# A change to a kernel

A Trainium2 kernel in raw Bass. Each change is traced through the code before it is run; then its result is given, and at the end why.

## The inputs

From the reference program:

~~~python
kernel_name = 'mk_xattn_ffn_d1_seqx_r8_7a9b1c'
~~~

The reference program's inputs, by name, type and shape:

~~~text
x: float32 [8, 56, 128]
ctx_768: float32 [8, 1500, 96]
L0_xattn_w_q: float32 [128, 1024]
L0_xattn_w_k: float32 [96, 1024]
L0_xattn_w_v: float32 [96, 1024]
L0_xattn_w_out: float32 [1024, 128]
L0_xattn_b_out: float32 [128]
L0_ffn_rhs: float32 [128, 128]
~~~

## The kernel

This version passes the check below. Parts that the changes do not touch are left out, as marked.

~~~python
from contextlib import ExitStack
import concourse.bass as bass
from concourse import mybir
F32 = mybir.dt.float32
F16 = mybir.dt.float16
BF16 = mybir.dt.bfloat16
ALU = mybir.AluOpType
ACT = mybir.ActivationFunctionType
AX = mybir.AxisListType
B, Q, D = 8, 56, 128
KV, DC = 1500, 96
H, DH = 16, 64
KP = 125
NT = KV // KP
ROWS = H * Q
HALF = ROWS // 2
NR = ROWS // 128
NC = 3
TC = NT // NC
CW = KV // NC
CN = 2 * DC + 1
PAIR = 2 * Q
NP = B // 2
HG = H // 2
LAG = 2
NPB = 4
G_UP = 16.0
G_DOWN = DH ** -0.5 / G_UP
EPS = 1e-5
QMAX = 127.0
ROUND = 1.5 * 2.0 ** 23
NFFN = 10
TILES = [(j, h) for j in range(NT) for h in (0, 1)]
LO_DVE = [(j, h) for j, h in TILES if h == 0 and j % 3 != 1]
LO_DVE_LAST = [(j, h) for j, h in TILES if h == 0 or j % 2 == 1]
PREP_HEAD = [(0, 0, "ct", 0), (0, 1, "ct", 1), (1, 0, "ct", 2), (1, 1, "g", 0), (2, 0, "g", 1)]
UT = [(4, 0, "ut", 0), (4, 1, "ut", 1)]
RHS = [(4, 0, "rhs", 0), (6, 0, "rhs", 1)]
OUT = [(5, 0, "out", 0), (5, 2, "out", 1), (10, 1, "ft", 0), (11, 0, "fm", 0)]
MAX_AT = [(3, 0), (3, 1), (3, 2), (4, 2), (5, 1), (5, 2), (6, 0), (6, 1), (6, 2), (7, 0), (7, 1),
          (7, 2), (8, 0), (8, 1), (8, 2), (9, 0), (9, 1), (9, 2), (10, 0), (10, 1), (10, 2)]
MAXES = [(j, a, "max", m) for m, (j, a) in enumerate(MAX_AT)]
MROW = [(11, 1, "mrow", 0), (11, 2, "mrow", 1)]
EIGHT_HEADS = [slice(0, 8, 2), slice(1, 8, 2), slice(8, H, 2), slice(9, H, 2)]
G_BANKS = [-1, 2, 3, 0]
M_BANKS = [0, 3, 1, -1]
def in_order(*lists):
    return [(what, m, j, a) for j, a, _, what, m in
            sorted((j, a, n, what, m) for n, l in enumerate(lists) for j, a, what, m in l)]
PREP = [(what, m, 0, 0) for l in (PREP_HEAD, MAXES, MROW) for _, _, what, m in l]
FIRST = in_order(RHS, PREP_HEAD, MAXES, MROW)
ODD = in_order(UT, PREP_HEAD, MAXES, MROW)
EVEN = in_order(OUT, UT, PREP_HEAD, MAXES, MROW)
LAST = in_order(UT)
TAIL = [("ut", 0, 0, 0), ("ut", 1, 0, 0), ("out", 0, 0, 0), ("out", 1, 0, 0), ("ft", 0, 0, 0), ("fm", 0, 0, 0)]
assert all(len(s) % 2 == 0 for s in (PREP, FIRST, ODD, EVEN, LAST, TAIL))
def uses(schedule, bank):
    return (len(schedule) + 1 - bank) // 2
class Step:
    def __init__(self, t0, schedule, i=None):
        self.t0, self.i, self.schedule = t0, i, schedule
        self.odd = t0 % 2
    def times(self, per, more=0):
        fixed = per * self.t0 + more
        return fixed if self.i is None else self.i * (2 * per) + fixed
    def pairs(self, per, more=0):
        fixed = per * ((self.t0 - 1) // 2) + more
        return fixed if self.i is None else self.i * per + fixed
    def freed(self, k):
        bank = k % 2
        fixed = uses(PREP, bank) + k // 2
        if self.t0 > 0:
            fixed += uses(FIRST, bank)
        if self.i is not None:
            if not self.odd:
                fixed += uses(ODD, bank)
            return self.i * (uses(ODD, bank) + uses(EVEN, bank)) + fixed
        if self.t0 > 0:
            fixed += 3 * (uses(ODD, bank) + uses(EVEN, bank))
        if self.t0 > B - 1:
            fixed += uses(LAST, bank)
        return fixed
class Prologue(Step):
    def __init__(self):
        super().__init__(-1, PREP)
        self.odd = 1
    def freed(self, k):
        return k // 2
def low_parts(batch):
    by_dve = LO_DVE_LAST if batch == B - 1 else LO_DVE
    return by_dve, [jh for jh in TILES if jh not in by_dve]
def at_least(eng, sem, value):
    if not isinstance(value, int) or value > 0:
        eng.wait_ge(sem, value)
def run_steps(eng, step):
    step(Step(0, FIRST))
    with eng.Fori(0, (B - 2) // 2) as i:
        step(Step(1, ODD, i))
        step(Step(2, EVEN, i))
    step(Step(B - 1, LAST))
def at(schedule, j, place):
    return [(k, what, m) for k, (what, m, jj, a) in enumerate(schedule) if (jj, a) == (j, place)]
def build(nc, x, ctx_kv, w_q, w_k, w_v, w_out, b_out, rhs, out):
    with ExitStack() as stack:
        def sb(name, shape, dt):
            return stack.enter_context(nc.sbuf_tensor(name, shape, dt))
        def psum(name, shape, dt):
            return stack.enter_context(nc.psum_tensor(name, shape, dt))
        def sem(name):
            return stack.enter_context(nc.semaphore(name))
        scores = psum("scores", [128, 2, 512], F32)
        side = psum("side", [128, 2, 512], F32)
        pc = psum("pc", [128, 4, 512], F32)
        ident = sb("ident", [128, 128], F32)
        ident16 = sb("ident16", [128, 128], F16)
        ones = sb("ones", [128, PAIR], F32)
        minus_half = sb("minus_half", [128, NP], F32)
        wq = sb("wq", [D, H * DH], F32)
        wk = sb("wk", [DC, H * DH], F32)
        wv = sb("wv", [DC, H * DH], F32)
        wo = sb("wo", [128, H // 2, D], F32)
        wqT = sb("wqT", [128, H // 2, D], F32)
        wkT = sb("wkT", [128, H // 2, DC], F32)
        wvT = sb("wvT", [128, H // 2, DC], F32)
        G_hi = sb("G_hi", [D, H, DC], F16)
        G_lo = sb("G_lo", [D, H, DC], F16)
        M = sb("M", [DC, H, D], F32)
        bias = sb("bias", [PAIR, D], F32)
        rhs_in = sb("rhs_in", [D, D], F32)
        rhsT_q = sb("rhsT_q", [D, D], F32)
# ... lines 131 to 135 left out
        x_in = sb("x_in", [PAIR, NP, D], F32)
# ... lines 137 to 150 left out
        maxes = sb("maxes", [128, NR, NC], F32)
        neg_max = sb("neg_max", [128, NR], F16)
# ... lines 153 to 173 left out
        x_loaded, x_rest_loaded = sem("x_loaded"), sem("x_rest_loaded")
        wq_loaded, wk_loaded = sem("wq_loaded"), sem("wk_loaded")
        wv_loaded, wo_loaded, rhs_loaded = sem("wv_loaded"), sem("wo_loaded"), sem("rhs_loaded")
        bias_loaded = sem("bias_loaded")
        c_loaded = [sem("c_loaded_even"), sem("c_loaded_odd")]
        out_stored = sem("out_stored")
        const_ready = sem("const_ready")
        w_full = sem("w_full")
        w_act, w_dve = sem("w_act"), sem("w_dve")
        G_hi_done, G_lo_done = sem("G_hi_done"), sem("G_lo_done")
        ln_step, ln_rstd, xn_done = sem("ln_step"), sem("ln_rstd"), sem("xn_done")
        xnT_full, xnT_hi_done, xnT_lo_done = sem("xnT_full"), sem("xnT_hi_done"), sem("xnT_lo_done")
        rhs_step = sem("rhs_step")
        const_step, late_const = sem("const_step"), sem("late_const")
# ... lines 188 to 195 left out
        side_free = [sem("side0_free"), sem("side1_free")]
        exp_done = sem("exp_done")
        ct_hi_done, g_hi_done = sem("ct_hi_done"), sem("g_hi_done")
# ... lines 199 to 204 left out
        neg_max_done = sem("neg_max_done")
# ... lines 206 to 210 left out
        x_dram = x.rearrange("(n two) q d -> (two q) n d", two=2)
        out_dram = out.rearrange("(n two) q d -> n (two q) d", two=2)
        @block.sync
        def _(sp):
            sp.dma_start(x_in[:, 0], x_dram[:, 0]).then_inc(x_loaded, 16)
            sp.dma_start(wk[:, :], w_k).then_inc(wk_loaded, 16)
            sp.dma_start(c32[:, 0], c_dram[0]).then_inc(c_loaded[0], 16)
            sp.dma_start(x_in[:, 1:NP], x_dram[:, 1:NP]).then_inc(x_rest_loaded, 16)
            sp.dma_start(wv[:, :], w_v).then_inc(wv_loaded, 16)
            sp.dma_start(c32[:, 1], c_dram[1]).then_inc(c_loaded[1], 16)
            sp.dma_start(rhs_in[:, :], rhs).then_inc(rhs_loaded, 16)
            for b in range(2, B):
                sp.wait_ge(ct_full, NC * (b - 1))
                sp.wait_ge(c_lo_done, b - 1)
                sp.dma_start(c32[:, b % 2], c_dram[b]).then_inc(c_loaded[b % 2], 16)
                if b >= 5 and b % 2 == 1:
                    p = (b - 5) // 2
                    sp.wait_ge(y_done, p + 1)
                    sp.dma_start(out_dram[p], y[:, p, :]).then_inc(out_stored, 16)
            for p in range(2, NP):
                sp.wait_ge(y_done, p + 1)
                sp.dma_start(out_dram[p], y[:, p, :]).then_inc(out_stored, 16)
            sp.wait_ge(out_stored, 16 * NP)
        @block.tensor
        def _(pe):
            def side_bank(s, k):
                at_least(pe, side_free[k % 2], s.freed(k))
                return side[:, k % 2]
            def transpose_c(s, k, c):
                n2 = (s.t0 + 1) % 2
                if c == 0:
                    at_least(pe, c_loaded[n2], s.times(8, 24 if not n2 else 16))
                bank = side_bank(s, k)
                for jj in range(TC):
                    mm = pe.transpose(bank[0:DC, jj * KP:(jj + 1) * KP], c32[:, n2, c * TC + jj],
                                      ident[0:KP, 0:KP])
                mm.then_inc(ct_full, 1)
            def make_g(s, k, half):
                bank = side_bank(s, k)
                first = s.times(Q, Q)
                cols = slice(first, first + Q) if s.i is None else bass.ds(first, Q)
                for h in range(HG):
                    part, head = bank[0:DC, h * Q:(h + 1) * Q], half * HG + h
                    pe.matmul(part, G_hi[:, head, :], xnT_hi[:, cols], start=True, stop=False)
                    pe.matmul(part, G_hi[:, head, :], xnT_lo[:, cols], start=False, stop=False)
                    mm = pe.matmul(part, G_lo[:, head, :], xnT_hi[:, cols], start=False, stop=True)
                mm.then_inc(g_full, 1)
            def first_pass(s, k, m):
                n2 = (s.t0 + 1) % 2
                r, c = m // NC, m % NC
                if m == 0:
                    pe.wait_ge(ct_hi_done, s.times(NC, 2 * NC))
                    pe.wait_ge(g_hi_done, s.times(2, 4))
                bank = side_bank(s, k)
                pe.matmul(bank[:, 0:CW], g_hi[:, n2, r * 128:(r + 1) * 128],
                          cT_hi[0:DC, n2, c * CW:(c + 1) * CW], start=True, stop=True).then_inc(max_full, 1)
            def turn_max(s, k, m):
                bank = side_bank(s, k)
                if m == 0:
                    pe.wait_ge(neg_max_done, s.times(1, 2))
                for r in range(4 * m, min(4 * m + 4, NR)):
                    mm = pe.matmul(bank[DC:DC + 1, (r % 4) * 128:(r % 4 + 1) * 128], neg_max[:, r:r + 1],
                                   ident16[:, :], start=True, stop=True)
                mm.then_inc(mrow_full, 1)
            def turn_u(s, k, m):
                bank = side_bank(s, k)
                if m == 0:
                    pe.wait_ge(u_done, s.times(1))
                for r in range(4 * m, min(4 * m + 4, NR)):
                    mm = pe.transpose(bank[0:DC, (r % 4) * 128:(r % 4 + 1) * 128], u[:, r, :], ident[:, :])
                mm.then_inc(ut_full, 1)
            def project_out(s, k, m):
                bank = side_bank(s, k)
                pe.wait_ge(side_free[(k + 1) % 2], s.freed(k + 1))
                for h in range(HG):
                    mm = pe.matmul(bank[0:PAIR, 0:D], uT[:, m * HG + h].rearrange("c b q -> c (b q)"),
                                   M[:, m * HG + h, :], start=(h == 0), stop=(h == HG - 1))
                mm.then_inc(out_full, 1)
            def turn_q(s, k, m):
                bank = side_bank(s, k)
                pe.wait_ge(ffn_step, s.pairs(NFFN, NFFN))
                pe.transpose(bank[:, 0:PAIR // 2].bitcast(F16), q_i[:, :],
                             ident16[0:PAIR, 0:PAIR]).then_inc(ft_full, 1)
            def linear(s, k, m):
                bank = side_bank(s, k)
                kt = [kk for kk, use in enumerate(s.schedule) if use[0] == "ft"][0]
                pe.wait_ge(side_free[kt % 2], s.freed(kt + 2))
                pe.matmul(bank[0:PAIR, 0:D], q_iT[:, :], rhs_i[:, :], start=True, stop=True)\
                    .then_inc(fm_full, 1)
            def rhs_work(s, k, m):
                bank = side_bank(s, k)
                if m == 0:
                    pe.wait_ge(rhs_loaded, 16)
                    pe.transpose(bank[:, 0:D], rhs_in[:, :], ident[:, :]).then_inc(rhs_full, 1)
                else:
                    pe.wait_ge(rhs_step, 6)
# ... lines 307 to 309 left out
            WORK = {"ct": transpose_c, "g": make_g, "max": first_pass, "mrow": turn_max, "ut": turn_u,
                    "out": project_out, "ft": turn_q, "fm": linear, "rhs": rhs_work}
            def side_work(s, j, place):
                for k, what, m in at(s.schedule, j, place):
                    WORK[what](s, k, m)
            def second_pass(s, j, half):
                b2 = s.t0 % 2
                kv = slice(j * KP, (j + 1) * KP)
                cols = slice(half * HALF, (half + 1) * HALF)
                if j == 0:
                    pe.wait_ge(side_free[half], s.freed(half))
                at_least(pe, exp_done, s.times(2 * NT, 2 * j + half - 1))
                bank = scores[0:KP, half, 0:HALF]
                pe.matmul(bank, cT_hi[:, b2, kv], g_lo[:, b2, cols], start=True, stop=False)
                pe.matmul(bank, cT_lo[:, b2, kv], g_hi[:, b2, cols], start=False, stop=False)
                pe.matmul(bank, cT_hi[0:DC, b2, kv], g_hi[:, b2, cols], start=False, stop=True)\
                    .then_inc(scores_full, 1)
            def p_times_c(s, j, t0_off=0):
# ... lines 328 to 335 left out
                for r in range(NR):
# ... lines 337 to 340 left out
                    mm = pe.matmul(acc[:, 0:DC + 1], prob_lo[:, j % NPB, rows], cn[:, b2, j, 0:DC + 1],
                                   start=False, stop=(j == NT - 1), skip_group_check=True)
                mm.then_inc(pc_done, 1)
            def step(s):
                for j in range(NT):
                    side_work(s, j, 0)
                    second_pass(s, j, 0)
                    side_work(s, j, 1)
                    second_pass(s, j, 1)
                    side_work(s, j, 2)
                    if j >= LAG:
                        p_times_c(s, j - LAG)
                    elif s.t0 > 0:
                        p_times_c(s, NT - LAG + j, -1)
            def turn_weights(w, bank, rows, block, i):
                return pe.transpose(bank[:, i * rows:(i + 1) * rows], w[:, block * 128:(block + 1) * 128],
                                    ident[0:rows, 0:rows])
            def turn_x(p):
                pe.wait_ge(xn_done, p + 1)
                bank = scores[:, 0] if p == 0 else pc[:, 2]
                return pe.transpose(bank[:, p * PAIR:(p + 1) * PAIR], xn[:, p, :], ident[0:PAIR, 0:PAIR])
            def by_eight(banks, parts):
                each = [scores[parts, 1] if b < 0 else pc[parts, b] for b in banks]
                return [each[0:2], each[2:4]]
            def head_product(banks, h, left, right, width):
                i, part = h % 8 // 2, slice(DH * (h % 2), DH * (h % 2) + DH)
                mm = pe.matmul(banks[h // 8][h % 2][:, i * width:(i + 1) * width], left[part, h // 2, :],
                               right[part, h // 2, :], start=True, stop=True)
                if i == 3:
                    mm.then_inc(w_full, 1)
            pro = Prologue()
            pe.wait_ge(const_ready, 1)
            pe.wait_ge(wk_loaded, 16)
            for half in range(2):
                for i in range(4):
                    mm = turn_weights(wk, pc[:, 2 + half], DC, 4 * half + i, i)
                mm.then_inc(w_full, 1)
            pe.wait_ge(wq_loaded, 16)
            for half in range(2):
                for i in range(4):
                    mm = turn_weights(wq, pc[:, half], D, 4 * half + i, i)
                mm.then_inc(w_full, 1)
            turn_x(0).then_inc(xnT_full, 1)
            for k in range(2):
                transpose_c(pro, k, k)
            pe.wait_ge(w_act, 2)
            pe.wait_ge(w_dve, 2)
            g_banks = by_eight(G_BANKS, slice(0, 128))
            for h in range(H):
                head_product(g_banks, h, wqT, wkT, DC)
            transpose_c(pro, 2, 2)
            pe.wait_ge(xnT_lo_done, 1)
            for half in range(2):
                pe.wait_ge(G_lo_done, 2 * half + 2)
                make_g(pro, 3 + half, half)
            pe.wait_ge(wv_loaded, 16)
            for half, bank in enumerate([pc[:, 1], scores[:, 0]]):
                for i in range(4):
                    mm = turn_weights(wv, bank, DC, 4 * half + i, i)
                mm.then_inc(w_full, 1)
            m_banks = by_eight(M_BANKS, slice(0, DC))
            for m in range(NR * NC):
                first_pass(pro, 5 + m, m)
                if m == 1:
                    for p in range(1, NP):
                        mm = turn_x(p)
                    mm.then_inc(xnT_full, 1)
                if 3 <= m < 3 + H:
                    if m == 3:
                        pe.wait_ge(w_act, 4)
                        pe.wait_ge(wo_loaded, 16)
                    head_product(m_banks, m - 3, wvT, wo, D)
            pe.wait_ge(late_const, 5)
            turn_max(pro, 26, 0)
            turn_max(pro, 27, 1)
            pe.wait_ge(w_act, 8)
            pe.wait_ge(xnT_lo_done, 2)
            run_steps(pe, step)
            s = Step(B, TAIL)
            for j in range(NT - LAG, NT):
                p_times_c(s, j, -1)
            for k, (what, m, _, _) in enumerate(TAIL):
                WORK[what](s, k, m)
        @block.scalar
        def _(act):
            act.dma_start(wq[:, :], w_q).then_inc(wq_loaded, 16)
            act.dma_start(wo[:, :, :], w_out.rearrange("(b p) n -> p b n", p=128)).then_inc(wo_loaded, 16)
            act.dma_start(bias[:, :], b_out.rearrange("(a n) -> a n", a=1).to_broadcast([PAIR, D]))\
                .then_inc(bias_loaded, 16)
            def ct_hi(s, k, c):
                act.wait_ge(ct_full, s.times(NC, NC + c + 1))
                act.activation(cT_hi[0:DC, (s.t0 + 1) % 2, c * CW:(c + 1) * CW], side[0:DC, k % 2, 0:CW],
                               ACT.Copy).then_inc(ct_hi_done, 1)
            def g_hi_half(s, k, half):
                act.wait_ge(g_full, s.times(2, 2 + half + 1))
                act.activation(g_hi[:, (s.t0 + 1) % 2, half * HALF:(half + 1) * HALF],
                               side[0:DC, k % 2, 0:HALF], ACT.Copy, scale=G_DOWN).then_inc(g_hi_done, 1)
            def max_row(s, k, m):
                if m == 0:
                    act.wait_ge(mrow_full, s.times(2, 2 + m + 1))
                    act.activation(g_lo[DC:DC + 1, (s.t0 + 1) % 2, 0:512], side[DC:DC + 1, k % 2, 0:512],
                                   ACT.Copy).then_inc(side_free[k % 2], 1)
            def u_turned(s, k, m):
                act.wait_ge(ut_full, s.times(2, -2 + m + 1))
# ... lines 445 to 460 left out
            WORK = {"ct": ct_hi, "g": g_hi_half, "mrow": max_row, "ut": u_turned, "rhs": rhs_out}
            def side_work(s, j, place):
                for k, what, m in at(s.schedule, j, place):
                    if what in WORK:
                        WORK[what](s, k, m)
            def exp_half(s, j, half):
                act.wait_ge(scores_full, s.times(2 * NT, 2 * j + half + 1))
                at_least(act, pc_done, s.times(NT, j - NPB + 1))
                act.activation(prob[:, j % NPB, half * HALF:(half + 1) * HALF], scores[0:KP, half, 0:HALF],
                               ACT.Exp).then_inc(exp_done, 1)
            def split_c(s):
                n2 = (s.t0 + 1) % 2
                at_least(act, c_loaded[n2], s.times(8, 24 if not n2 else 16))
                at_least(act, pc_done, s.times(NT))
                act.activation(cn[:, n2, :, 0:DC], c32[:, n2], ACT.Copy).then_inc(c_hi_done, 1)
            def step(s):
                for j in range(NT):
                    side_work(s, j, 0)
                    exp_half(s, j, 0)
                    side_work(s, j, 1)
                    exp_half(s, j, 1)
                    side_work(s, j, 2)
                    if j == 2 and s.t0 < B - 1:
                        split_c(s)
            def copy_weights(full, to, bank, rows):
                act.wait_ge(w_full, full)
                act.activation(to.rearrange("p a c -> p (a c)"), bank[:, 0:4 * rows], ACT.Copy).then_inc(w_act, 1)
            def copy_g(full, heads, bank):
                act.wait_ge(w_full, full)
                act.activation(G_hi[:, heads, :], bank[:, 0:4 * DC].rearrange("p (h c) -> p h c", h=4),
                               ACT.Copy, scale=G_UP).then_inc(G_hi_done, 1)
            def copy_xnT(full, bank, cols):
                act.wait_ge(xnT_full, full)
                act.activation(xnT_hi[:, cols], bank[:, cols], ACT.Copy).then_inc(xnT_hi_done, 1)
            pro = Prologue()
            copy_weights(1, wkT[:, 0:4, :], pc[:, 2], DC)
            copy_weights(3, wqT[:, 0:4, :], pc[:, 0], D)
            copy_xnT(1, scores[:, 0], slice(0, PAIR))
            ct_hi(pro, 0, 0)
            ct_hi(pro, 1, 1)
            for n, bank in enumerate(G_BANKS):
                copy_g(5 + n, EIGHT_HEADS[n], (scores[:, 1] if bank < 0 else pc[:, bank]))
            ct_hi(pro, 2, 2)
            for half in range(2):
                g_hi_half(pro, 3 + half, half)
            copy_weights(9, wvT[:, 0:4, :], pc[:, 1], DC)
            copy_weights(10, wvT[:, 4:8, :], scores[:, 0], DC)
            split_c(pro)
            copy_xnT(2, pc[:, 2], slice(PAIR, B * Q))
            for n, bank in enumerate(M_BANKS):
                act.wait_ge(w_full, 11 + n)
                source = scores[0:DC, 1] if bank < 0 else pc[0:DC, bank]
                act.activation(M[:, EIGHT_HEADS[n], :],
                               source[:, 0:4 * D].rearrange("p (h c) -> p h c", h=4), ACT.Copy)\
                    .then_inc(w_act, 1)
            max_row(pro, 26, 0)
            run_steps(act, step)
            s = Step(B, TAIL)
            for m in range(2):
                u_turned(s, m, m)
        @block.vector
        def _(dve):
            def ct_lo(s, k, c):
                n2 = (s.t0 + 1) % 2
                cols = slice(c * CW, (c + 1) * CW)
                dve.wait_ge(ct_hi_done, s.times(NC, NC + c + 1))
                dve.tensor_tensor(cT_lo[:, n2, cols], side[0:DC, k % 2, 0:CW], cT_hi[0:DC, n2, cols],
                                  ALU.subtract).then_inc(side_free[k % 2], 1)
            def g_lo_half(s, k, half):
                n2 = (s.t0 + 1) % 2
                cols = slice(half * HALF, (half + 1) * HALF)
                dve.wait_ge(g_hi_done, s.times(2, 2 + half + 1))
                dve.scalar_tensor_tensor(out=g_lo[0:DC, n2, cols], in0=side[0:DC, k % 2, 0:HALF],
                                         scalar=G_DOWN, in1=g_hi[:, n2, cols], op0=ALU.mult,
                                         op1=ALU.subtract).then_inc(side_free[k % 2], 1)
            def max_row(s, k, m):
                if m == 1:
                    dve.wait_ge(mrow_full, s.times(2, 2 + m + 1))
                    dve.tensor_copy(g_lo[DC:DC + 1, (s.t0 + 1) % 2, 512:ROWS],
                                    side[DC:DC + 1, k % 2, 0:ROWS - 512]).then_inc(side_free[k % 2], 1)
            def chunk_max(s, k, m):
                dve.wait_ge(max_full, s.times(NR * NC, NR * NC + m + 1))
                dve.tensor_reduce(maxes[:, m // NC, m % NC:m % NC + 1], side[:, k % 2, 0:CW], AX.X,
                                  ALU.max).then_inc(side_free[k % 2], 1)
                if m == NR * NC - 1:
                    dve.wait_ge(side_free[k % 2], s.freed(k + 2))
                    at_least(dve, mrow_full, s.times(2, 2))
                    dve.tensor_reduce(neg_max[:, :], maxes[:, :, :], AX.X, ALU.max,
                                      negate=True).then_inc(neg_max_done, 1)
            def take_u(s):
                dve.wait_ge(pc_done, s.times(NT))
                parts = [(slice(0, 4), pc[:, 0:4, 0:CN]), (slice(4, NR), pc[:, 0:NR - 4, CN:2 * CN])]
                for rows, acc in parts:
                    dve.reciprocal(rsum[:, rows], acc[:, :, DC]).then_inc(rsum_done, 1)
                for n, (rows, acc) in enumerate(parts):
                    dve.wait_ge(rsum_done, s.times(2, -2 + n + 1))
                    count = rows.stop - rows.start
                    dve.tensor_tensor(u_part[:, rows, :], acc,
                                      rsum[:, rows].rearrange("p (r a) -> p r a", a=1).to_broadcast([128, count, CN]),
                                      ALU.mult).then_inc(u_part_done, 1)
            def finish_x1(s, k, m):
                dve.wait_ge(out_full, s.pairs(2, m + 1))
                if m == 0:
# ... lines 564 to 567 left out
                    dve.tensor_tensor(x1_part[:, :], side[0:PAIR, k % 2, 0:D], resid, ALU.add)\
                        .then_inc(side_free[k % 2], 1)
                    return
                k0 = [kk for kk, use in enumerate(s.schedule) if use[0] == "out"][0]
                dve.wait_ge(side_free[k0 % 2], s.freed(k0 + 2))
                dve.tensor_tensor(x1[:, :], side[0:PAIR, k % 2, 0:D], x1_part[:, :], ALU.add)\
                    .then_inc(side_free[k % 2], 1)
                dve.wait_ge(side_free[k % 2], s.freed(k + 2))
                dve.bn_stats(st2[:, :], x1[:, :]).then_inc(ffn_step, 1)
            def row_moments(s):
                dve.bn_aggr(mv2[:, :], st2[:, :]).then_inc(ffn_step, 1)
                dve.wait_ge(ffn_step, s.pairs(NFFN, 2))
                dve.tensor_scalar(ve2[:, :], mv2[:, 1:2], EPS, None, ALU.add).then_inc(ffn_step, 1)
            def normalise(s):
                dve.wait_ge(rstd2_done, s.pairs(1, 1))
                dve.tensor_scalar(xn2[:, :], x1[:, :], mv2[:, 0:1], rstd2[:, :], ALU.subtract, ALU.mult)\
                    .then_inc(ffn_step, 1)
            def row_max(s):
                dve.wait_ge(ffn_step, s.pairs(NFFN, 4))
                dve.tensor_reduce(row_sc[:, 0:1], xn2[:, :], AX.X, ALU.max, apply_absolute_value=True)\
                    .then_inc(ffn_step, 1)
            def row_scale(s):
                dve.wait_ge(ffn_step, s.pairs(NFFN, 5))
                dve.tensor_scalar(row_sc[:, 1:2], row_sc[:, 0:1], 1e-12, 1.0 / QMAX, ALU.max, ALU.mult)\
                    .then_inc(ffn_step, 1)
            def row_inverse(s):
                dve.wait_ge(ffn_step, s.pairs(NFFN, 6))
                dve.reciprocal(row_sc[:, 2:3], row_sc[:, 1:2]).then_inc(ffn_step, 1)
            def clip_high(s):
                dve.wait_ge(ffn_step, s.pairs(NFFN, 7))
                dve.tensor_scalar(q_a[:, :], xn2[:, :], row_sc[:, 2:3], QMAX, ALU.mult, ALU.min)\
                    .then_inc(ffn_step, 1)
            def clip_low(s):
                dve.wait_ge(ffn_step, s.pairs(NFFN, 8))
                dve.tensor_scalar(q_b[:, :], q_a[:, :], -QMAX, ROUND, ALU.max, ALU.add).then_inc(ffn_step, 1)
            def to_integers(s):
                dve.wait_ge(ffn_step, s.pairs(NFFN, 9))
                dve.tensor_scalar(q_i[:, :], q_b[:, :], ROUND, None, ALU.subtract).then_inc(ffn_step, 1)
            QUANTISE = {(8, 0): normalise, (8, 1): row_max, (8, 2): row_scale, (9, 0): row_inverse,
                        (9, 1): clip_high, (9, 2): clip_low, (10, 0): to_integers}
            def take_qT(s, k, m):
                dve.wait_ge(ft_full, s.pairs(1, 1))
                dve.tensor_copy(q_iT[:, :], side[:, k % 2, 0:PAIR // 2].bitcast(F16))\
                    .then_inc(side_free[k % 2], 1)
# ... lines 612 to 644 left out
            WORK = {"ct": ct_lo, "g": g_lo_half, "max": chunk_max, "mrow": max_row, "out": finish_x1, "ft": take_qT,
                    "fm": finish_pair, "rhs": rhs_quantise}
            def side_work(s, j, place):
                for k, what, m in at(s.schedule, j, place):
                    if what in WORK:
                        WORK[what](s, k, m)
# ... lines 651 to 655 left out
            def step(s):
                for j in range(NT):
                    if j == 2 and s.t0 > 0:
                        take_u(s)
                    pair = s.t0 > 0 and not s.odd
                    side_work(s, j, 0)
                    if pair and (j, 0) in QUANTISE:
                        QUANTISE[j, 0](s)
                    side_work(s, j, 1)
                    if pair and (j, 1) in QUANTISE:
                        QUANTISE[j, 1](s)
                    moments = j == 6 and pair
                    if moments:
                        dve.wait_ge(ffn_step, s.pairs(NFFN, 1))
                    for jh in low_parts(s.t0)[0]:
                        if jh[0] == j:
                            prob_low(s, *jh)
                    if moments:
                        row_moments(s)
                    side_work(s, j, 2)
                    if pair and (j, 2) in QUANTISE:
                        QUANTISE[j, 2](s)
# ... lines 678 to 680 left out
            def ln_moments(pairs, counted):
                for n, p in enumerate(pairs):
                    dve.bn_stats(st1[:, p, :], x_in[:, p, :]).then_inc(ln_step, 1)
                for n, p in enumerate(pairs):
                    dve.wait_ge(ln_step, counted + n + 1)
                    dve.bn_aggr(mv1[:, p, :], st1[:, p, :]).then_inc(ln_step, 1)
                dve.wait_ge(ln_step, counted + 2 * len(pairs))
                dve.tensor_scalar(ve1[:, pairs[0]:pairs[-1] + 1], mv1[:, pairs[0]:pairs[-1] + 1, 1], EPS, None,
                                  ALU.add).then_inc(ln_step, 1)
            def ln_apply(p):
                dve.tensor_scalar(xn[:, p, :], x_in[:, p, :], mv1[:, p, 0:1], rstd1[:, p:p + 1],
                                  ALU.subtract, ALU.mult).then_inc(xn_done, 1)
            def copy_weights(full, to, bank, rows):
                dve.wait_ge(w_full, full)
                dve.tensor_copy(to.rearrange("p a c -> p (a c)"), bank[:, 0:4 * rows]).then_inc(w_dve, 1)
            def low_g(n):
                heads, bank = EIGHT_HEADS[n], (scores[:, 1] if G_BANKS[n] < 0 else pc[:, G_BANKS[n]])
                dve.wait_ge(G_hi_done, n + 1)
                dve.scalar_tensor_tensor(out=G_lo[:, heads, :],
                                         in0=bank[:, 0:4 * DC].rearrange("p (h c) -> p h c", h=4),
                                         scalar=G_UP, in1=G_hi[:, heads, :], op0=ALU.mult, op1=ALU.subtract)\
                    .then_inc(G_lo_done, 1)
            def low_xnT(hi_done, bank, cols):
                dve.wait_ge(xnT_hi_done, hi_done)
                dve.tensor_tensor(xnT_lo[:, cols], bank[:, cols], xnT_hi[:, cols], ALU.subtract)\
                    .then_inc(xnT_lo_done, 1)
            dve.wait_ge(x_loaded, 16)
            ln_moments([0], 0)
            copy_weights(2, wkT[:, 4:8, :], pc[:, 3], DC)
            dve.wait_ge(ln_rstd, 1)
            ln_apply(0)
            copy_weights(4, wqT[:, 4:8, :], pc[:, 1], D)
            pro = Prologue()
            low_xnT(1, scores[:, 0], slice(0, PAIR))
            ct_lo(pro, 0, 0)
            ct_lo(pro, 1, 1)
            for n in range(4):
                low_g(n)
            ct_lo(pro, 2, 2)
            g_lo_half(pro, 3, 0)
            dve.wait_ge(x_rest_loaded, 16)
            ln_moments([1, 2, 3], 3)
            g_lo_half(pro, 4, 1)
            for m in range(NR * NC):
                chunk_max(pro, 5 + m, m)
                if m == 0:
                    dve.wait_ge(ln_rstd, 2)
                    for p in range(1, NP):
                        ln_apply(p)
                if m == 4:
                    low_xnT(2, pc[:, 2], slice(PAIR, B * Q))
            max_row(pro, 27, 1)
            dve.wait_ge(xb_ready, 1)
            run_steps(dve, step)
            s = Step(B, TAIL)
            take_u(s)
            dve.wait_ge(u_part_done, s.times(2))
            dve.tensor_tensor(u[:, :, :], u_part[:, :, 0:DC], u_part[:, :, DC + 1:CN], ALU.add).then_inc(u_done, 1)
# ... lines 739 to 747 left out
        def _(pool):
            def prob_low(s, j, half):
                pool.wait_ge(exp_done, s.times(2 * NT, 2 * j + half + 1))
                cols = slice(half * HALF, (half + 1) * HALF)
                pool.tensor_tensor(prob_lo[:, j % NPB, cols], prob[:, j % NPB, cols], prob_hi[:, j % NPB, cols],
                                   ALU.subtract).then_inc(lo_pool, 1)
            def add_u(s):
                pool.wait_ge(u_part_done, s.times(2))
                at_least(pool, ut_full, s.times(2, -2))
                pool.tensor_tensor(u[:, :, :], u_part[:, :, 0:DC], u_part[:, :, DC + 1:CN],
                                   ALU.add).then_inc(u_done, 1)
            def split_c(s):
                n2 = (s.t0 + 1) % 2
                pool.wait_ge(c_hi_done, s.times(1, 2))
                pool.tensor_tensor(cn[:, n2, :, DC + 1:CN], c32[:, n2], cn[:, n2, :, 0:DC],
                                   ALU.subtract).then_inc(c_lo_done, 1)
            def row_std(s):
                pool.wait_ge(ffn_step, s.pairs(NFFN, 3))
                pool.tensor_tensor(rstd2[:, :], ve2[:, :], minus_half[0:PAIR, 0:1], ALU.pow)\
                    .then_inc(rstd2_done, 1)
            def step(s):
                for j in range(NT):
                    if j == 3 and s.t0 > 0:
                        add_u(s)
                    if j == 4 and s.t0 < B - 1:
                        split_c(s)
                    if j == 7 and s.t0 > 0 and not s.odd:
                        row_std(s)
                    for jh in low_parts(s.t0)[1]:
                        if jh[0] == j:
                            prob_low(s, *jh)
            pool.memset(ident[:, :], 0.0).then_inc(const_step, 1)
            pool.wait_ge(const_step, 1)
            pool.affine_select(out=ident[:, :], in_=ident[:, :], compare_op=ALU.not_equal, fill=1.0, base=0,
                               pattern=[[-1, 128]], channel_multiplier=1).then_inc(const_ready, 1)
            pool.wait_ge(minus_half_ready, 1)
            pool.wait_ge(ln_step, 3)
            pool.tensor_tensor(rstd1[:, 0:1], ve1[:, 0:1], minus_half[0:PAIR, 0:1], ALU.pow).then_inc(ln_rstd, 1)
            pool.wait_ge(ln_step, 2 * NP + 2)
            pool.tensor_tensor(rstd1[:, 1:NP], ve1[:, 1:NP], minus_half[0:PAIR, 1:NP], ALU.pow)\
                .then_inc(ln_rstd, 1)
            pool.wait_ge(const_ready, 1)
            pool.tensor_copy(ident16[:, :], ident[:, :]).then_inc(late_const, 1)
            pool.memset(ones[:, :], 1.0).then_inc(late_const, 1)
            split_c(Prologue())
            pool.wait_ge(bias_loaded, 16)
            pool.wait_ge(x_rest_loaded, 16)
            pool.tensor_tensor(xb[:, :, :], x_in[:, :, :],
                               bias[:, :].rearrange("p (a d) -> p a d", a=1).to_broadcast([PAIR, NP, D]),
                               ALU.add).then_inc(xb_ready, 1)
            pool.wait_ge(xb_ready, 1)
            pool.memset(cT_hi[DC:DC + 1, 1, :], 1.0).then_inc(late_const, 1)
            pool.wait_ge(late_const, 5)
            run_steps(pool, step)
            row_std(Step(B, TAIL))
_INS = ["x", "ctx_768", "L0_xattn_w_q", "L0_xattn_w_k", "L0_xattn_w_v", "L0_xattn_w_out", "L0_xattn_b_out",
        "L0_ffn_rhs"]
def kernel(**inputs):
    import numpy as _np
# ... lines 807 to 811 left out
    for name in _INS:
        a = _np.ascontiguousarray(inputs[name])
        arrays[f"in_{name}"] = a
        args.append(nc.dram_tensor(f"in_{name}", a.shape, _mybir.dt.from_np(a.dtype), kind="ExternalInput").ap())
    args.append(nc.dram_tensor("out_y", (B, Q, D), F32, kind="ExternalOutput").ap())
# ... lines 817 to 820 left out
~~~

## The check

Each version is built for the chip and then run in the instruction-level simulator with its race detector on. The run must end, and the outputs must be finite and agree with the reference within bounds. A version can fail by a data race, a semaphore race, a deadlock, NaN or inf, wrong values, a read of memory that it has not written, or a refusal by the build. The simulator fills memory that was never written with NaN and refuses most reads of bytes that still belong to an earlier tile.

## Change 1, to the kernel above

~~~diff
--- before.py
+++ after.py
@@ -40,14 +40,23 @@
 MAX_AT = [(3, 0), (3, 1), (3, 2), (4, 2), (5, 1), (5, 2), (6, 0), (6, 1), (6, 2), (7, 0), (7, 1),
           (7, 2), (8, 0), (8, 1), (8, 2), (9, 0), (9, 1), (9, 2), (10, 0), (10, 1), (10, 2)]
 MAXES = [(j, a, "max", m) for m, (j, a) in enumerate(MAX_AT)]
-MROW = [(11, 1, "mrow", 0), (11, 2, "mrow", 1)]
+MROW = [(8, 2, "mrow", 0), (11, 1, "mrow", 1)]
+MROW_AFTER = [3 * NC + 2, NR * NC - 1]
 EIGHT_HEADS = [slice(0, 8, 2), slice(1, 8, 2), slice(8, H, 2), slice(9, H, 2)]
-G_BANKS = [-1, 2, 3, 0]
-M_BANKS = [0, 3, 1, -1]
+G_BANKS = [-1, 2, 3, 1]
+M_BANKS = [0, 3, 2, -1]
 def in_order(*lists):
     return [(what, m, j, a) for j, a, _, what, m in
             sorted((j, a, n, what, m) for n, l in enumerate(lists) for j, a, what, m in l)]
-PREP = [(what, m, 0, 0) for l in (PREP_HEAD, MAXES, MROW) for _, _, what, m in l]
+def prepare():
+    yield from (("ct", 0), ("ct", 1), ("ct", 2), ("g", 0))
+    for m in range(NR * NC):
+        if m == NC:
+            yield "g", 1
+        yield "max", m
+        if m in MROW_AFTER:
+            yield "mrow", MROW_AFTER.index(m)
+PREP = [(what, m, 0, 0) for what, m in prepare()]
 FIRST = in_order(RHS, PREP_HEAD, MAXES, MROW)
 ODD = in_order(UT, PREP_HEAD, MAXES, MROW)
 EVEN = in_order(OUT, UT, PREP_HEAD, MAXES, MROW)
@@ -98,6 +107,8 @@
         step(Step(1, ODD, i))
         step(Step(2, EVEN, i))
     step(Step(B - 1, LAST))
+def use_of(schedule, what, m):
+    return [k for k, use in enumerate(schedule) if use[:2] == (what, m)][0]
 def at(schedule, j, place):
     return [(k, what, m) for k, (what, m, jj, a) in enumerate(schedule) if (jj, a) == (j, place)]
 def build(nc, x, ctx_kv, w_q, w_k, w_v, w_out, b_out, rhs, out):
@@ -121,7 +132,7 @@
         wo = sb("wo", [128, H // 2, D], F32)
         wqT = sb("wqT", [128, H // 2, D], F32)
         wkT = sb("wkT", [128, H // 2, DC], F32)
-        wvT = sb("wvT", [128, H // 2, DC], F32)
+        wvT = sb("wvT", [128, H, DC], F32)
         G_hi = sb("G_hi", [D, H, DC], F16)
         G_lo = sb("G_lo", [D, H, DC], F16)
         M = sb("M", [DC, H, D], F32)
@@ -177,6 +188,7 @@
         bias_loaded = sem("bias_loaded")
         c_loaded = [sem("c_loaded_even"), sem("c_loaded_odd")]
         out_stored = sem("out_stored")
+        wvT_zeroed = sem("wvT_zeroed")
         const_ready = sem("const_ready")
         w_full = sem("w_full")
         w_act, w_dve = sem("w_act"), sem("w_dve")
@@ -215,7 +227,6 @@
             sp.dma_start(x_in[:, 0], x_dram[:, 0]).then_inc(x_loaded, 16)
             sp.dma_start(wk[:, :], w_k).then_inc(wk_loaded, 16)
             sp.dma_start(c32[:, 0], c_dram[0]).then_inc(c_loaded[0], 16)
-            sp.dma_start(x_in[:, 1:NP], x_dram[:, 1:NP]).then_inc(x_rest_loaded, 16)
             sp.dma_start(wv[:, :], w_v).then_inc(wv_loaded, 16)
             sp.dma_start(c32[:, 1], c_dram[1]).then_inc(c_loaded[1], 16)
             sp.dma_start(rhs_in[:, :], rhs).then_inc(rhs_loaded, 16)
@@ -260,14 +271,15 @@
                 r, c = m // NC, m % NC
                 if m == 0:
                     pe.wait_ge(ct_hi_done, s.times(NC, 2 * NC))
+                    pe.wait_ge(g_hi_done, s.times(2, 3))
+                if m == 3 * NC:
                     pe.wait_ge(g_hi_done, s.times(2, 4))
                 bank = side_bank(s, k)
                 pe.matmul(bank[:, 0:CW], g_hi[:, n2, r * 128:(r + 1) * 128],
                           cT_hi[0:DC, n2, c * CW:(c + 1) * CW], start=True, stop=True).then_inc(max_full, 1)
             def turn_max(s, k, m):
                 bank = side_bank(s, k)
-                if m == 0:
-                    pe.wait_ge(neg_max_done, s.times(1, 2))
+                pe.wait_ge(neg_max_done, s.times(2, 3 + m))
                 for r in range(4 * m, min(4 * m + 4, NR)):
                     mm = pe.matmul(bank[DC:DC + 1, (r % 4) * 128:(r % 4 + 1) * 128], neg_max[:, r:r + 1],
                                    ident16[:, :], start=True, stop=True)
@@ -317,7 +329,11 @@
                 kv = slice(j * KP, (j + 1) * KP)
                 cols = slice(half * HALF, (half + 1) * HALF)
                 if j == 0:
-                    pe.wait_ge(side_free[half], s.freed(half))
+                    before = PREP if s.t0 == 0 else FIRST if s.t0 == 1 and s.i is None else \
+                        ODD if s.t0 == 2 else EVEN
+                    km = use_of(before, "mrow", half)
+                    later = len([k for k in range(km + 2, len(before), 2)])
+                    pe.wait_ge(side_free[km % 2], s.freed(km % 2) - later)
                 at_least(pe, exp_done, s.times(2 * NT, 2 * j + half - 1))
                 bank = scores[0:KP, half, 0:HALF]
                 pe.matmul(bank, cT_hi[:, b2, kv], g_lo[:, b2, cols], start=True, stop=False)
@@ -357,64 +373,65 @@
                                     ident[0:rows, 0:rows])
             def turn_x(p):
                 pe.wait_ge(xn_done, p + 1)
-                bank = scores[:, 0] if p == 0 else pc[:, 2]
+                bank = scores[:, 0] if p == 0 else pc[:, 1]
                 return pe.transpose(bank[:, p * PAIR:(p + 1) * PAIR], xn[:, p, :], ident[0:PAIR, 0:PAIR])
-            def by_eight(banks, parts):
-                each = [scores[parts, 1] if b < 0 else pc[parts, b] for b in banks]
-                return [each[0:2], each[2:4]]
-            def head_product(banks, h, left, right, width):
+            def product_g(h):
+                b = G_BANKS[h // 8 * 2 + h % 2]
+                bank = scores[:, 1] if b < 0 else pc[:, b]
                 i, part = h % 8 // 2, slice(DH * (h % 2), DH * (h % 2) + DH)
-                mm = pe.matmul(banks[h // 8][h % 2][:, i * width:(i + 1) * width], left[part, h // 2, :],
-                               right[part, h // 2, :], start=True, stop=True)
+                mm = pe.matmul(bank[:, i * DC:(i + 1) * DC], wqT[part, h // 2, :], wkT[part, h // 2, :],
+                               start=True, stop=True)
+                if i == 3:
+                    mm.then_inc(w_full, 1)
+            def product_m(h):
+                b, i = M_BANKS[h // 4], h % 4
+                bank = scores[0:DC, 1] if b < 0 else pc[0:DC, b]
+                mm = pe.matmul(bank[:, i * D:(i + 1) * D], wvT[:, h, :], wo[:, h // 2, :], start=True, stop=True)
                 if i == 3:
                     mm.then_inc(w_full, 1)
             pro = Prologue()
             pe.wait_ge(const_ready, 1)
+            pe.wait_ge(wq_loaded, 16)
+            for half in range(2):
+                for i in range(4):
+                    mm = turn_weights(wq, pc[:, half], D, 4 * half + i, i)
+                mm.then_inc(w_full, 1)
             pe.wait_ge(wk_loaded, 16)
             for half in range(2):
                 for i in range(4):
                     mm = turn_weights(wk, pc[:, 2 + half], DC, 4 * half + i, i)
-                mm.then_inc(w_full, 1)
-            pe.wait_ge(wq_loaded, 16)
-            for half in range(2):
-                for i in range(4):
-                    mm = turn_weights(wq, pc[:, half], D, 4 * half + i, i)
                 mm.then_inc(w_full, 1)
             turn_x(0).then_inc(xnT_full, 1)
             for k in range(2):
                 transpose_c(pro, k, k)
             pe.wait_ge(w_act, 2)
             pe.wait_ge(w_dve, 2)
-            g_banks = by_eight(G_BANKS, slice(0, 128))
             for h in range(H):
-                head_product(g_banks, h, wqT, wkT, DC)
+                product_g(h)
             transpose_c(pro, 2, 2)
+            pe.wait_ge(wv_loaded, 16)
             pe.wait_ge(xnT_lo_done, 1)
-            for half in range(2):
-                pe.wait_ge(G_lo_done, 2 * half + 2)
-                make_g(pro, 3 + half, half)
-            pe.wait_ge(wv_loaded, 16)
-            for half, bank in enumerate([pc[:, 1], scores[:, 0]]):
+            for half, bank in enumerate([pc[:, 0], scores[:, 0]]):
                 for i in range(4):
                     mm = turn_weights(wv, bank, DC, 4 * half + i, i)
                 mm.then_inc(w_full, 1)
-            m_banks = by_eight(M_BANKS, slice(0, DC))
-            for m in range(NR * NC):
-                first_pass(pro, 5 + m, m)
-                if m == 1:
+            pe.wait_ge(G_lo_done, 2)
+            for k, (what, m, _, _) in enumerate(PREP[3:], 3):
+                if (what, m) == ("g", 1):
+                    pe.wait_ge(G_lo_done, 4)
+                WORK[what](pro, k, m)
+                if (what, m) == ("max", NC):
                     for p in range(1, NP):
                         mm = turn_x(p)
                     mm.then_inc(xnT_full, 1)
-                if 3 <= m < 3 + H:
-                    if m == 3:
-                        pe.wait_ge(w_act, 4)
+                if what == "max" and NC < m <= NC + H:
+                    if m == NC + 1:
+                        pe.wait_ge(w_act, 6)
                         pe.wait_ge(wo_loaded, 16)
-                    head_product(m_banks, m - 3, wvT, wo, D)
+                        pe.wait_ge(xnT_lo_done, 2)
+                    product_m(m - NC - 1)
+            pe.wait_ge(w_act, 10)
             pe.wait_ge(late_const, 5)
-            turn_max(pro, 26, 0)
-            turn_max(pro, 27, 1)
-            pe.wait_ge(w_act, 8)
-            pe.wait_ge(xnT_lo_done, 2)
             run_steps(pe, step)
             s = Step(B, TAIL)
             for j in range(NT - LAG, NT):
@@ -424,6 +441,7 @@
         @block.scalar
         def _(act):
             act.dma_start(wq[:, :], w_q).then_inc(wq_loaded, 16)
+            act.dma_start(x_in[:, 1:NP], x_dram[:, 1:NP]).then_inc(x_rest_loaded, 16)
             act.dma_start(wo[:, :, :], w_out.rearrange("(b p) n -> p b n", p=128)).then_inc(wo_loaded, 16)
             act.dma_start(bias[:, :], b_out.rearrange("(a n) -> a n", a=1).to_broadcast([PAIR, D]))\
                 .then_inc(bias_loaded, 16)
@@ -493,27 +511,36 @@
                 act.wait_ge(xnT_full, full)
                 act.activation(xnT_hi[:, cols], bank[:, cols], ACT.Copy).then_inc(xnT_hi_done, 1)
             pro = Prologue()
-            copy_weights(1, wkT[:, 0:4, :], pc[:, 2], DC)
-            copy_weights(3, wqT[:, 0:4, :], pc[:, 0], D)
+            copy_weights(1, wqT[:, 0:4, :], pc[:, 0], D)
+            copy_weights(3, wkT[:, 0:4, :], pc[:, 2], DC)
             copy_xnT(1, scores[:, 0], slice(0, PAIR))
             ct_hi(pro, 0, 0)
             ct_hi(pro, 1, 1)
             for n, bank in enumerate(G_BANKS):
                 copy_g(5 + n, EIGHT_HEADS[n], (scores[:, 1] if bank < 0 else pc[:, bank]))
-            ct_hi(pro, 2, 2)
-            for half in range(2):
-                g_hi_half(pro, 3 + half, half)
-            copy_weights(9, wvT[:, 0:4, :], pc[:, 1], DC)
-            copy_weights(10, wvT[:, 4:8, :], scores[:, 0], DC)
+                if n == 1:
+                    ct_hi(pro, 2, 2)
+            g_hi_half(pro, 3, 0)
+            act.wait_ge(wvT_zeroed, 1)
+            for half, bank in enumerate([pc[:, 0], scores[:, 0]]):
+                act.wait_ge(w_full, 9 + half)
+                for odd in (0, 1):
+                    part = slice(DH * odd, DH * odd + DH)
+                    act.activation(wvT[part, 8 * half + odd:8 * half + 8:2, :],
+                                   bank[part, 0:4 * DC].rearrange("p (a c) -> p a c", a=4), ACT.Copy)\
+                        .then_inc(w_act, 1)
+                if half == 0:
+                    g_hi_half(pro, use_of(PREP, "g", 1), 1)
+            copy_xnT(2, pc[:, 1], slice(PAIR, B * Q))
             split_c(pro)
-            copy_xnT(2, pc[:, 2], slice(PAIR, B * Q))
             for n, bank in enumerate(M_BANKS):
+                if n == 3:
+                    max_row(pro, use_of(PREP, "mrow", 0), 0)
                 act.wait_ge(w_full, 11 + n)
                 source = scores[0:DC, 1] if bank < 0 else pc[0:DC, bank]
-                act.activation(M[:, EIGHT_HEADS[n], :],
+                act.activation(M[:, 4 * n:4 * n + 4, :],
                                source[:, 0:4 * D].rearrange("p (h c) -> p h c", h=4), ACT.Copy)\
                     .then_inc(w_act, 1)
-            max_row(pro, 26, 0)
             run_steps(act, step)
             s = Step(B, TAIL)
             for m in range(2):
@@ -542,10 +569,11 @@
                 dve.wait_ge(max_full, s.times(NR * NC, NR * NC + m + 1))
                 dve.tensor_reduce(maxes[:, m // NC, m % NC:m % NC + 1], side[:, k % 2, 0:CW], AX.X,
                                   ALU.max).then_inc(side_free[k % 2], 1)
-                if m == NR * NC - 1:
+                if m in MROW_AFTER:
                     dve.wait_ge(side_free[k % 2], s.freed(k + 2))
                     at_least(dve, mrow_full, s.times(2, 2))
-                    dve.tensor_reduce(neg_max[:, :], maxes[:, :, :], AX.X, ALU.max,
+                    tiles = slice(0, 4) if m == MROW_AFTER[0] else slice(4, NR)
+                    dve.tensor_reduce(neg_max[:, tiles], maxes[:, tiles, :], AX.X, ALU.max,
                                       negate=True).then_inc(neg_max_done, 1)
             def take_u(s):
                 dve.wait_ge(pc_done, s.times(NT))
@@ -706,30 +734,27 @@
                     .then_inc(xnT_lo_done, 1)
             dve.wait_ge(x_loaded, 16)
             ln_moments([0], 0)
-            copy_weights(2, wkT[:, 4:8, :], pc[:, 3], DC)
             dve.wait_ge(ln_rstd, 1)
             ln_apply(0)
-            copy_weights(4, wqT[:, 4:8, :], pc[:, 1], D)
+            copy_weights(2, wqT[:, 4:8, :], pc[:, 1], D)
+            dve.wait_ge(x_rest_loaded, 16)
+            ln_moments([1, 2, 3], 3)
+            copy_weights(4, wkT[:, 4:8, :], pc[:, 3], DC)
             pro = Prologue()
             low_xnT(1, scores[:, 0], slice(0, PAIR))
             ct_lo(pro, 0, 0)
+            dve.wait_ge(ln_rstd, 2)
+            for p in range(1, NP):
+                ln_apply(p)
             ct_lo(pro, 1, 1)
             for n in range(4):
                 low_g(n)
-            ct_lo(pro, 2, 2)
-            g_lo_half(pro, 3, 0)
-            dve.wait_ge(x_rest_loaded, 16)
-            ln_moments([1, 2, 3], 3)
-            g_lo_half(pro, 4, 1)
-            for m in range(NR * NC):
-                chunk_max(pro, 5 + m, m)
-                if m == 0:
-                    dve.wait_ge(ln_rstd, 2)
-                    for p in range(1, NP):
-                        ln_apply(p)
-                if m == 4:
-                    low_xnT(2, pc[:, 2], slice(PAIR, B * Q))
-            max_row(pro, 27, 1)
+                if n == 1:
+                    ct_lo(pro, 2, 2)
+            for k, (what, m, _, _) in enumerate(PREP[3:], 3):
+                WORK[what](pro, k, m)
+                if (what, m) == ("max", NC + 1):
+                    low_xnT(2, pc[:, 1], slice(PAIR, B * Q))
             dve.wait_ge(xb_ready, 1)
             run_steps(dve, step)
             s = Step(B, TAIL)
@@ -783,6 +808,7 @@
             pool.wait_ge(minus_half_ready, 1)
             pool.wait_ge(ln_step, 3)
             pool.tensor_tensor(rstd1[:, 0:1], ve1[:, 0:1], minus_half[0:PAIR, 0:1], ALU.pow).then_inc(ln_rstd, 1)
+            pool.memset(wvT[:, :, :], 0.0).then_inc(wvT_zeroed, 1)
             pool.wait_ge(ln_step, 2 * NP + 2)
             pool.tensor_tensor(rstd1[:, 1:NP], ve1[:, 1:NP], minus_half[0:PAIR, 1:NP], ALU.pow)\
                 .then_inc(ln_rstd, 1)
~~~

### Trace

1. The hunks in diff order.
 - Schedule tables: `MROW` becomes (8,2) and (11,1). `MROW_AFTER` = [11, 20]. `G_BANKS` ends in 1, and `M_BANKS` becomes [0,3,2,-1]. `prepare()` defines `PREP`, with "g",1 after max 2, "mrow",0 after max 11 and "mrow",1 after max 20.
 - `use_of` is new. `wvT` grows from 8 to 16 blocks. Semaphore `wvT_zeroed` is added.
 - SP: the `x_in[:, 1:NP]` load moves to the ACT queue.
 - PE helpers: `first_pass` waits on `g_hi_done` at two points, `turn_max` waits on `neg_max_done` per m, and `second_pass` waits on the release of "mrow" instead of the whole bank.
 - PE prologue: wq is turned before wk, wv goes to pc[0] and scores[0], turn_x goes to pc[1], `product_m` uses all 128 rows, and one loop walks `PREP[3:]`.
 - ACT prologue: new order; four wvT copies raise `w_act`; `max_row` sits inside the M_BANKS loop at n == 3.
 - DVE: `neg_max` is reduced in two parts; the prologue walks `PREP[3:]`.
 - Pool: a `memset` of wvT.

2. Numbering of `PREP`. ct0, ct1, ct2, g0 are k = 0..3; max 0..2 are k = 4..6; g1 is k = 7; max m is k = m + 5 for m = 3..11 (max 11 is 16); mrow0 is k = 17; max 12 is 18; max 13 is 19; max 20 is 26; mrow1 is 27. The length is 28, even, as before. FIRST and ODD keep 30 entries and EVEN 34, so `uses` is unchanged.

3. Does the counting of `neg_max_done` hold? It is raised twice per batch. `s.times(2, 3 + m)` gives 1 and 2 in the prologue and 3 and 4 in step 0. The rewrite of `neg_max` waits `mrow_full` ≥ `s.times(2, 2)`, which is both turns of the previous batch. Tiles 0..3 need maxes 0..11 and are reduced after max 11. This is consistent.

4. Does `second_pass` wait for the right copy? For t0 = 0, km = 17 and `later` = 5 (19, 21, 23, 25, 27), so the wait is 14 − 5 = 9 on bank 1, which is the release of k = 17. Half 1 waits for 14. In EVEN, mrow0 is k = 24 with 4 later uses and mrow1 is k = 33 with none. Step(1, ODD, i) always takes EVEN, although its predecessor at i = 0 is FIRST, where mrow0 (k = 22) has 3 later uses. The value is then one too low, but `transpose_c` at (0,0) has already waited for the full `s.freed(0)` on bank 0. LAST has no ct, and there EVEN is its true predecessor. Closed.

5. The count of `w_full`. wq gives 1, 2; wk gives 3, 4; `product_g` with i == 3 gives 5..8; wv gives 9, 10. `product_m(h)` raises it at h = 3, 7, 11, 15, giving 11, 12, 13, 14. The copies wait for 1, 2, 3, 4, then 5 + n, 9 + half, 11 + n. The values agree with their producers.

6. Are the reused banks free? wv enters pc[0] after `w_act` ≥ 2, and scores[0] after `xnT_lo_done` ≥ 1. turn_x enters pc[1] after `G_lo_done` ≥ 4, waited at "g",1; by then the last reader of G bank 1 is through. M enters pc[0] after `w_act` ≥ 6, which is two weight copies plus four wvT copies. pc[2], pc[3] and scores[1] hold G products whose last reader, `low_g`, is covered by the same `G_lo_done` wait. Closed.

7. Who writes wvT? Pool zeros all of it, and ACT waits `wvT_zeroed` before its half-row copies. The other 64 rows of each block are zero, so `wvT[:, h, :]` against `wo[:, h // 2, :]` gives one head's product. Both operands start at partition 0, and the output occupies 96 rows of one bank. Legal and fully written.

8. Is `g_hi` complete for the early maxes? max 0 now waits for `g_hi_done` ≥ 1, and tiles 0..2 end at column 384, inside 448. Tile 3 starts at m = 9, where the wait is for 2. `g_hi_half(..., 1)` needs only the first wv bank ahead of it. Closed.

9. Does the early prologue move? DVE runs `low_xnT(2, ...)` after max 4; PE issues max 4 and only then waits `xnT_lo_done` ≥ 2. ACT's `copy_xnT(2, ...)` precedes the M copies, and turn_x comes at max 3. No cycle up to here.

10. Who frees the bank used by mrow0, and when? k = 17 is bank 1. In `max_row`, m == 0 is ACT's, ending in `.then_inc(side_free[k % 2], 1)`; DVE's `max_row` acts only for m == 1. In ACT's prologue it is called by `if n == 3: max_row(pro, use_of(PREP, "mrow", 0), 0)`, after the bodies of n = 0, 1, 2. The body of n = 2 begins with `act.wait_ge(w_full, 11 + n)`, that is 13.

11. When does `w_full` reach 13? At `product_m(11)`. The loop calls `product_m(m - NC - 1)` after max m, so h = 11 follows max 15. h = 3 follows max 7 (value 11) and h = 7 follows max 11 (value 12).

12. Can PE get from max 11 to max 15? mrow0 (k = 17) waits `side_free[1]` ≥ 8, the releases of k = 1, 3, ..., 15, all by DVE, and runs. max 12 (k = 18) uses bank 0 and runs, followed by `product_m(8)`. max 13 (k = 19) calls `side_bank`, which waits `side_free[1]` ≥ `Prologue.freed(19)` = 19 // 2 = 9. The ninth release is the one for k = 17, ACT's `max_row`. Without it the count is 8.

13. The cycle is closed. PE stands at max 13 on `side_free[1]` ≥ 9, with `w_full` at 12. ACT stands at n = 2 on `w_full` ≥ 13, with `max_row` behind it in its stream. DVE finishes max 12 and waits on `max_full` for max 13. Nothing else raises `side_free[1]` or `w_full`. The Trainium skill's architecture overview says that each engine has its own instruction stream and that engines meet only through semaphores, so no other path frees them. Could timing avoid it? No: both waits are fixed counts in program order.

14. Remaining places. The moved `x_in` load still raises `x_rest_loaded` by 16, and both of its consumers keep their waits. The extra wvT blocks add 8 × 96 × 4 = 3072 bytes per partition, a small growth. `linear` waits on ft at k = 29, bank 1, for `freed(31)`, which counts ft's release. The bodies of `finish_pair`, `u_turned` and `rhs_work` are partly left out, but the stall comes in the prologue before any of them.

15. Weighing. No earlier race, unwritten read or illegal operand was found. The stall at max 13 of the prologue is met on every schedule, because ACT places the release of side bank 1 behind a wait that PE can satisfy only after that release. The forecast is that the run never leaves the prologue: a deadlock.

Verdict before the run: it deadlocks (chance of passing: 3 in 100).

### Result

The version failed with a data race.

~~~text
RaceCondition: Single-core race (core 0)
READ(ident16) without proper synchronization with prior op WRITE(ident16) which is Pool instruction #11, but this READ is only synchronized with Pool instructions through #10.
Prior Instruction I-3541 :  PL TensorCopy wait:S[const_ready]>=1 out=[dt.float16@ident16_set:[[128, 128], [1, 128]]] in=[dt.float32@ident_set:[[128, 128], [1, 128]]]  update:S[late_const]++1
Current Instruction I-248 :  PE Matmult wait:S[neg_max_done]>=1 out=[dt.float32@side_set+98816:[[1024, 1], [1, 128]]] in=[dt.float16@ident16_set:[[128, 128], [1, 128]], dt.float16@neg_max_set:[[7, 128], [1, 1]]] start_tensor_calc=True stop_tensor_calc=True tile_size=(128, 32) tile_position=(0, 96) 
~~~

## Trying a fix

The PE `Matmult` that waits for `neg_max_done` ≥ 1 is the first `turn_max`; it reads `ident16`. The writer is Pool instruction #11, the `TensorCopy` that raises `late_const`, and PE is synchronized with Pool only through #10. The change walks `PREP[3:]` and turns mrow 0 after max 11, but left `pe.wait_ge(late_const, 5)` behind the loop. The wait must precede mrow 0. A count of 1 might not name the copy, since only three of the five increments are printed; 5 covers all.

The race hid the deadlock of steps 10 to 13: max 13 needs nine releases of `side_free[1]`, while ACT's `max_row` stands behind `w_full` ≥ 13. It must follow M copy 1, whose count of 12 precedes mrow 0. A repair on PE's side would move more work.

~~~diff
--- before.py
+++ after.py
@@ -420,4 +420,6 @@
                 if (what, m) == ("g", 1):
                     pe.wait_ge(G_lo_done, 4)
+                if (what, m) == ("mrow", 0):
+                    pe.wait_ge(late_const, 5)
                 WORK[what](pro, k, m)
                 if (what, m) == ("max", NC):
@@ -432,5 +434,4 @@
                     product_m(m - NC - 1)
             pe.wait_ge(w_act, 10)
-            pe.wait_ge(late_const, 5)
             run_steps(pe, step)
             s = Step(B, TAIL)
@@ -535,5 +536,5 @@
             split_c(pro)
             for n, bank in enumerate(M_BANKS):
-                if n == 3:
+                if n == 2:
                     max_row(pro, use_of(PREP, "mrow", 0), 0)
                 act.wait_ge(w_full, 11 + n)
~~~

All five `late_const` increments now precede both reads of `ident16` by `turn_max`. Pool's last one needs ACT's `split_c`, which needs only PE work up to max 3, so the earlier wait should close no cycle; the two unprinted increments are likely early. ACT reaches `max_row` with `w_full` at 12, the ninth release frees max 13, and `product_m(11)` then gives 13. The remaining risk is a fault in the steps or in left-out lines that the first stop hid. Chance of passing: 84 in 100.

The patched version passed the check.

The run confirms both moves together; neither was run alone, and the patched version was not run on a chip. The patch cures both faults. The wait for 5 orders more than the read needs: mrow 0 also waits for Pool's `split_c`, `xb` and the `cT_hi` row, which it does not read. "It must follow M copy 1" is false: among the M copies, `max_row` need only precede the wait for 13. It must still follow ACT's `copy_xnT(2, ...)` and `split_c(pro)`, since PE's way to mrow 0 needs both. That the two unprinted increments come early was a guess.

## Why change 1 failed

Rule, from the message and the code: a read needs a wait, its own or through a chain over other engines, that orders it after another engine's write that it uses. In the kernel before the change `pe.wait_ge(late_const, 5)` stood directly before `turn_max(pro, 26, 0)`. The waits that moved with mrow 0 are on `side_free[1]` and `neg_max_done`, and neither depends on the copy.

The second fault has its own rule: a release must not stand behind a wait that the engine needing the release satisfies only afterwards. Before the change ACT's `max_row` came after all four M copies, but PE also turned mrow 0 after all the maxes and head products, so the order was safe.

The Trainium skill's overview page calls unsynced concurrent access to the same memory a real hazard, so a chip could multiply `neg_max` by bytes that are not yet the identity; the faulty version was not run on a chip.

The trace in hindsight. Step 3 counted rightly but stopped short. It closed `turn_max` on the count of `neg_max_done` and never asked who writes its other operand, `ident16[:, :]`. Step 15 then said "No earlier race, unwritten read or illegal operand was found". There was an earlier race, and the diff shows it: the `turn_max(pro, ...)` calls are removed from below `pe.wait_ge(late_const, 5)`, while that line stays as context after the loop. Step 1 did not note it.

The cycle in steps 10 to 13 recounts correctly. It is a second fault, but no run met it, since the race at k = 17 comes earlier in PE's own stream; step 15's forecast that the check would end in a deadlock was therefore false. The patched version lacks the cycle: with `if n == 2:`, `max_row` follows only `w_full` ≥ 12, raised after max 11.

To carry over. When calls move above a wait that stays where it was, list every operand of the moved instruction with its writer, and for each that another engine writes find a wait, direct or through a chain, that still orders the write before the read. A deadlock found later in the same engine's stream does not decide which failure comes first.
